# Ordering the first expert-tile loads on the sync queue against the shared-expert matmuls that read the memory beneath them

A Trainium2 kernel in raw Bass, reviewed for correctness before it was run.

## The reference

~~~python
import numpy as np
import jax
import jax.numpy as jnp
def _softmax(x, axis=-1):
    return jax.nn.softmax(x, axis=axis)
def _gelu(x):
    return jax.nn.gelu(x, approximate=True)
def _silu(x):
    return jax.nn.silu(x)
def _sigmoid(x):
    return jax.nn.sigmoid(x)
def _layernorm(x, axis=-1, eps=1e-05):
    m = jnp.mean(x, axis=axis, keepdims=True)
    v = jnp.var(x, axis=axis, keepdims=True)
    return (x - m) / jnp.sqrt(v + eps)
def _scatter_add(tgt, idx, src, axis=0):
    return tgt.at[idx].add(src)
def _segment_sum(src, seg, n):
    return jax.ops.segment_sum(src, seg, n)
kernel_name = 'mk_adaln_d1_jaxref_r8_c24b73'
def setup_inputs(seed: int=0):
    np.random.seed(seed)
    _w = jnp.asarray
    def _L0_attn_setup():
        import jax, jax.numpy as jnp
        import numpy as np
        B, S, D, H = (2, 256, 256, 16)
        HD = D // H
        key = jax.random.key(seed)
        kx, kq, kk, kv, ko = jax.random.split(key, 5)
        scale = 1.0 / np.sqrt(D)
        return {'x': jax.random.normal(kx, (B, S, D), dtype=jnp.float32), 'wq': jax.random.normal(kq, (D, D), dtype=jnp.float32) * scale, 'wk': jax.random.normal(kk, (D, D), dtype=jnp.float32) * scale, 'wv': jax.random.normal(kv, (D, D), dtype=jnp.float32) * scale, 'wo': jax.random.normal(ko, (D, D), dtype=jnp.float32) * scale}
    _L0_attn_in = _L0_attn_setup()
    def _L0_ffn_setup():
        import jax, jax.numpy as jnp
        import numpy as np
        HIDDEN = 256
        NUM_EXPERTS = 32
        TOP_K = 4
        D_MOE = 96
        D_SHARED = 512
        B, S = (1, 256)
        def _moe_forward(hidden_states, gate_w, gate_up_proj, down_proj, shared_gate_w, shared_up_w, shared_down_w, shared_expert_gate_w):
            Bb, Ss, d = hidden_states.shape
            x = hidden_states.reshape(-1, d)
            T = x.shape[0]
            router_logits = x @ gate_w.T
            routing_weights = jax.nn.softmax(router_logits.astype(jnp.float32), axis=-1)
            topk_w, topk_idx = jax.lax.top_k(routing_weights, TOP_K)
            topk_w = topk_w / (jnp.sum(topk_w, axis=-1, keepdims=True) + 1e-20)
            topk_w = topk_w.astype(x.dtype)
            comb = jnp.zeros((T, NUM_EXPERTS), x.dtype).at[jnp.arange(T)[:, None], topk_idx].add(topk_w)
            sh = jax.nn.silu(x @ shared_gate_w.T) * (x @ shared_up_w.T)
            shared_out = sh @ shared_down_w.T
            shared_gate = jax.nn.sigmoid(x @ shared_expert_gate_w.T)
            out0 = shared_gate * shared_out
            def body(acc, inp):
                gu_w, dn_w, w_e = inp
                gu = x @ gu_w.T
                gate, up = (gu[:, :D_MOE], gu[:, D_MOE:])
                h = jax.nn.silu(gate) * up
                y = h @ dn_w.T
                return (acc + w_e[:, None] * y, None)
            out, _ = jax.lax.scan(body, out0, (gate_up_proj, down_proj, comb.T))
            return out.reshape(Bb, Ss, d)
        key = jax.random.key(seed)
        ks = jax.random.split(key, 8)
        sc = 0.02
        return {'hidden_states': jax.random.normal(ks[0], (B, S, HIDDEN), jnp.float32), 'gate_w': jax.random.normal(ks[1], (NUM_EXPERTS, HIDDEN), jnp.float32) * sc, 'gate_up_proj': jax.random.normal(ks[2], (NUM_EXPERTS, 2 * D_MOE, HIDDEN), jnp.float32) * sc, 'down_proj': jax.random.normal(ks[3], (NUM_EXPERTS, HIDDEN, D_MOE), jnp.float32) * sc, 'shared_gate_w': jax.random.normal(ks[4], (D_SHARED, HIDDEN), jnp.float32) * sc, 'shared_up_w': jax.random.normal(ks[5], (D_SHARED, HIDDEN), jnp.float32) * sc, 'shared_down_w': jax.random.normal(ks[6], (HIDDEN, D_SHARED), jnp.float32) * sc, 'shared_expert_gate_w': jax.random.normal(ks[7], (1, HIDDEN), jnp.float32) * sc}
    _L0_ffn_in = _L0_ffn_setup()
    _L0_c = _w((lambda *s: np.random.randn(*s).astype(np.float32) * 0.05)(4, 256))
    _L0_wmod = _w((lambda *s: np.random.randn(*s).astype(np.float32) * 0.05)(256, 6 * 256) * 256 ** (-0.5))
    _d = {'L0_attn_x': _L0_attn_in['x'], 'L0_attn_wq': _L0_attn_in['wq'], 'L0_attn_wk': _L0_attn_in['wk'], 'L0_attn_wv': _L0_attn_in['wv'], 'L0_attn_wo': _L0_attn_in['wo'], 'L0_ffn_gate_w': _L0_ffn_in['gate_w'], 'L0_ffn_gate_up_proj': _L0_ffn_in['gate_up_proj'], 'L0_ffn_down_proj': _L0_ffn_in['down_proj'], 'L0_ffn_shared_gate_w': _L0_ffn_in['shared_gate_w'], 'L0_ffn_shared_up_w': _L0_ffn_in['shared_up_w'], 'L0_ffn_shared_down_w': _L0_ffn_in['shared_down_w'], 'L0_ffn_shared_expert_gate_w': _L0_ffn_in['shared_expert_gate_w'], 'L0_c': _L0_c, 'L0_wmod': _L0_wmod}
    _x0 = _d['L0_attn_x']
    _d['L0_attn_x'] = jax.random.normal(jax.random.fold_in(jax.random.key(seed), 1), (4, 512, 256), dtype=_x0.dtype)
    del _x0
    return _d
def reference(L0_attn_x, L0_attn_wq, L0_attn_wk, L0_attn_wv, L0_attn_wo, L0_ffn_gate_w, L0_ffn_gate_up_proj, L0_ffn_down_proj, L0_ffn_shared_gate_w, L0_ffn_shared_up_w, L0_ffn_shared_down_w, L0_ffn_shared_expert_gate_w, L0_c, L0_wmod):
    def _L0_attn_ref(x, wq, wk, wv, wo):
        import jax, jax.numpy as jnp
        import numpy as np
        B, S, D, H = (2, 256, 256, 16)
        HD = D // H
        bsz, seqlen, dim = x.shape
        xq = (x @ wq.T).reshape(bsz, seqlen, H, HD)
        xk = (x @ wk.T).reshape(bsz, seqlen, H, HD)
        xv = (x @ wv.T).reshape(bsz, seqlen, H, HD)
        scores = jnp.einsum('bqhd,bkhd->bhqk', xq, xk)
        probs = jax.nn.softmax(scores.astype(jnp.float32), axis=-1).astype(xq.dtype)
        out = jnp.einsum('bhqk,bkhd->bqhd', probs, xv).reshape(bsz, seqlen, dim)
        return out @ wo.T
    def _L0_ffn_ref(hidden_states, gate_w, gate_up_proj, down_proj, shared_gate_w, shared_up_w, shared_down_w, shared_expert_gate_w):
        import jax, jax.numpy as jnp
        import numpy as np
        HIDDEN = 256
        NUM_EXPERTS = 32
        TOP_K = 4
        D_MOE = 96
        D_SHARED = 512
        B, S = (1, 256)
        def _moe_forward(hidden_states, gate_w, gate_up_proj, down_proj, shared_gate_w, shared_up_w, shared_down_w, shared_expert_gate_w):
            Bb, Ss, d = hidden_states.shape
            x = hidden_states.reshape(-1, d)
            T = x.shape[0]
            router_logits = x @ gate_w.T
            routing_weights = jax.nn.softmax(router_logits.astype(jnp.float32), axis=-1)
            topk_w, topk_idx = jax.lax.top_k(routing_weights, TOP_K)
            topk_w = topk_w / (jnp.sum(topk_w, axis=-1, keepdims=True) + 1e-20)
            topk_w = topk_w.astype(x.dtype)
            comb = jnp.zeros((T, NUM_EXPERTS), x.dtype).at[jnp.arange(T)[:, None], topk_idx].add(topk_w)
            sh = jax.nn.silu(x @ shared_gate_w.T) * (x @ shared_up_w.T)
            shared_out = sh @ shared_down_w.T
            shared_gate = jax.nn.sigmoid(x @ shared_expert_gate_w.T)
            out0 = shared_gate * shared_out
            def body(acc, inp):
                gu_w, dn_w, w_e = inp
                gu = x @ gu_w.T
                gate, up = (gu[:, :D_MOE], gu[:, D_MOE:])
                h = jax.nn.silu(gate) * up
                y = h @ dn_w.T
                return (acc + w_e[:, None] * y, None)
            out, _ = jax.lax.scan(body, out0, (gate_up_proj, down_proj, comb.T))
            return out.reshape(Bb, Ss, d)
        return _moe_forward(hidden_states, gate_w, gate_up_proj, down_proj, shared_gate_w, shared_up_w, shared_down_w, shared_expert_gate_w)
    x = L0_attn_x
    mod = (_silu(L0_c) @ L0_wmod).reshape(L0_c.shape[0], 6, 1, -1)
    sa, ca, ga, sb, cb, gb = (mod[:, 0], mod[:, 1], mod[:, 2], mod[:, 3], mod[:, 4], mod[:, 5])
    ga = (2 * (ga >= 0) - 1) * jnp.maximum(jnp.abs(ga), 0.25)
    gb = (2 * (gb >= 0) - 1) * jnp.maximum(jnp.abs(gb), 0.25)
    h = _layernorm(x, axis=-1) * (1 + ca) + sa
    x = x + ga * _L0_attn_ref(h, L0_attn_wq, L0_attn_wk, L0_attn_wv, L0_attn_wo)
    h = _layernorm(x, axis=-1) * (1 + cb) + sb
    x = x + gb * _L0_ffn_ref(h, L0_ffn_gate_w, L0_ffn_gate_up_proj, L0_ffn_down_proj, L0_ffn_shared_gate_w, L0_ffn_shared_up_w, L0_ffn_shared_down_w, L0_ffn_shared_expert_gate_w)
    return x
_drawn_inputs = setup_inputs
def setup_inputs(seed=0):
    import zlib
    import numpy as np
    out = dict(_drawn_inputs(seed))
    spreads = {}
    factors = {'L0_ffn_gate_w': 8.0,
     'L0_ffn_gate_up_proj': 8.0,
     'L0_ffn_down_proj': 8.0,
     'L0_ffn_shared_gate_w': 8.0,
     'L0_ffn_shared_up_w': 8.0,
     'L0_ffn_shared_down_w': 8.0,
     'L0_ffn_shared_expert_gate_w': 8.0}
    for name, (base, spread) in spreads.items():
        noise = np.random.default_rng([zlib.crc32(name.encode()), seed]).standard_normal(out[name].shape)
        drawn = base * np.exp(spread * noise) if base else spread * noise
        out[name] = jnp.asarray(drawn.astype(out[name].dtype))
    for name, factor in factors.items():
        out[name] = (out[name] * factor).astype(out[name].dtype)
    return out
~~~

## The kernel before

This version failed with a data race:

~~~text
RaceCondition: Single-core race (core 0)
WRITE(xe) without proper synchronization with prior op READ(h2T) which is PE instruction #1086, but this WRITE is only synchronized with PE instructions through #1055. The current op is SDMA packets on HWDGE queue of SP (qSPDynamicHW) engines 0,1,2,3,4,5,6,7,8,9,10,11,12,13,14,15 (#270 on engine 0).
Prior Instruction I-4573 :  PE Matmult wait:S[misc5_free]>=6 out=[dt.float32@ps_set+1536:[[4096, 128], [1, 512]]] in=[dt.float32@h2T_set+2048:[[3072, 128], [1, 512]], dt.float32@sup_sb_set+384:[[1024, 128], [1, 128]]] start_tensor_calc=True stop_tensor_calc=False tile_size=(128, 128) tile_position=(0, 0) 
Current Instruction I-611 :  SP DMACopy out=[dt.float32@xe_set+3612:[[4128, 128], [1, 258]], R64[SP_bcreg0_lo:SP_bcreg0_hi]] in=[dt.float32@dispatched_set:R[SP_tmp_609][[258, 128], [1, 258]], R64[SP_bcreg0_lo:SP_bcreg0_hi]] queue=qSPDynamicHW mode=Copy oob_is_err=True cce_op=AluOpType.bypass single_packet=False ant_dge_precooked=True  update:S[xe_ld7]+=16
~~~

Parts that the change does not touch are left out, as marked.

~~~python
from contextlib import ExitStack
import concourse.bass as bass
from concourse import mybir
ALU = mybir.AluOpType
ACT = mybir.ActivationFunctionType
AXX = mybir.AxisListType.X
F32 = mybir.dt.float32
F32R = mybir.dt.float32r
I32 = mybir.dt.int32
U32 = mybir.dt.uint32
P = 128
B, S, D = 4, 512, 256
H, HD = 16, 16
KD = D // P
TJ = S // P
NT = B * TJ
G = 4
NG = H // G
E, TOPK, DM, DS = 32, 4, 96, 512
CAP = P + B * S
MT = B * S * TOPK // P + E
ROW = D + 2
SKIP = 1 << 20
NY = B * S * TOPK
EPS = 1e-5
XP = 8
YP = 4
CR = 8
WP = 6
BY_PE = (4, 6, 8, 10, 12, 14)
# ... lines 31 to 41 left out
class Turn:
    LEAD = ("TP0", "TP1", "QK0", "QK1", "QK2", "QK3", "V0", "V1", "MAX3")
    FIRST = {"MAX0": 0, "TP0": 1, "TP1": 3, "QK0": 5, "QK1": 7, "MAX1": 8, "MOD0": 9, "MOD1": 11, "V0": (13, 15),
             "MAX2": 16, "MODT": 17, "QK2": (19, 21), "QK3": (23, 25), "MAX3": 26, "V1": (27, 29), "NT0": 30, "NT1": 31}
    MIDDLE = {"MAX0": 0, "QK0": 1, "WO0": 3, "WO1": 5, "QK1": (7, 9), "MAX1": 10, "V0": (11, 13), "HT0": 14, "HT1": 15,
              "MAX2": 16, "LOG": 17, "QK2": (19, 21), "QK3": 23, "MAX3": 24, "RANK": 25, "V1": (27, 29), "NT0": 30, "NT1": 31}
    LAST = {"MAX0": 0, "WO0": 3, "WO1": 5, "MAX1": 8, "HT0": 12, "HT1": 13, "LOG": 15, "MAX2": 16, "RANK": 20}
    WHEN = {"NORM": (10, 11, 12, 13), "TOP": 18, "EXPERTS": 19, "SHIFT": 20, "EXPS": 21, "ONE": 21, "CHOICE": 22, "BEFORE": 23,
            "WEIGHTS": 25, "RANKED": 26, "SLOTS": 27, "ENDED": 28}
    WHEN_LAST = {"NORM": (10, 10, 11, 11), "TOP": 16, "EXPERTS": 16, "SHIFT": 16, "EXPS": 17, "ONE": 17, "CHOICE": 17, "BEFORE": 18,
# ... lines 52 to 83 left out
class Finish(Turn):
    CHAIN = {1: ("WO0", "WO1"), 6: ("HT0", "HT1"), 7: ("LOG",), 10: ("RANK", "CNT"), 15: ("TAB",)}
# ... lines 86 to 100 left out
class Late(Turn):
    BANKS = (4, 5, 0, 1)
    def __init__(self, b, used):
        super().__init__(b, {"late"}, used)
        s = B - 1
        self.shared = [f"SD0@{s - 1}", f"SD1@{s - 1}", f"SU0@{s}", f"SU1@{s}", f"SG2@{s}", f"SU2@{s}", f"SG3@{s}", f"SU3@{s}", f"SD0@{s}", f"SD1@{s}"]
        for n, name in enumerate(self.shared):
            self.take(name, self.BANKS[n % 4], used)
def adaln_moe_kernel(nc, x_in, wq, wk, wv, wo, gate, up, down, sgate, sup, sdown, c_in, wmod_in, out):
    ctx = ExitStack()
    with ctx:
        def sb(name, shape, dt=F32):
            return ctx.enter_context(nc.sbuf_tensor(name, shape, dt))
        def sem(name):
            return ctx.enter_context(nc.semaphore(name))
        def overlay(*stages):
            made, ends = [], []
            for specs in stages:
                with ExitStack() as here:
                    for name, shape, dt in specs:
                        made.append(here.enter_context(nc.sbuf_tensor(name, shape, dt)))
# ... lines 122 to 155 left out
        cT = sb("cT", [P, KD * B])
        ctmp = sb("ctmp", [P, KD * B])
        gtmp = sb("gtmp", [P, 2, D])
        pad_rows = sb("pad_rows", [P, ROW])
        bn = sb("bn", [P, NT, 6])
        mv = sb("mv", [P, NT, 2])
        rstd = sb("rstd", [P, NT])
        nmr = sb("nmr", [P, NT])
        mv2 = sb("mv2", [P, TJ, 2])
        nmr2 = sb("nmr2", [P, TJ])
        rstd2 = sb("rstd2", [P, TJ])
        veps = sb("veps", [P, NT])
        mhalf = sb("mhalf", [P, NT])
        max_q = sb("max_q", [P, 2, TJ, G])
        rsum = sb("rsum", [P, S // 32])
        iota_e, base_i = sb("iota_e", [P, E], I32), sb("base_i", [P, E], I32)
        iota_ef, base_f = sb("iota_ef", [P, E]), sb("base_f", [P, E])
        thr_i, thr_f = sb("thr_i", [P, NT], I32), sb("thr_f", [P, NT])
        tile_i, tile_f = sb("tile_i", [P, 1], I32), sb("tile_f", [P, 1])
        home = sb("home", [P, NT * TOPK], I32)
        tails = sb("tails", [P, NT, TOPK, 2])
        dest = sb("dest", [P, 2 * XP], I32)
        lg = sb("lg", [P, TJ, E + 1])
        v8 = sb("v8", [P, TJ, 8])
        i8 = sb("i8", [P, TJ, 8], U32)
        z4, s4, sgt = (sb(n, [P, TJ]) for n in ("z4", "s4", "sgt"))
        p4, e4 = sb("p4", [P, TJ, TOPK]), sb("e4", [P, TJ, TOPK])
        sg = sb("sg", [P, NT])
        before = sb("before", [P, TJ + 1, E])
        slot_f = sb("slot_f", [P, TJ * TOPK])
        slot_i = sb("slot_i", [P, TJ * TOPK], I32)
        ntile, ctile = sb("ntile", [P, E]), sb("ctile", [P, E])
        tcol = sb("tcol", [P, 6])
        tcol2 = sb("tcol2", [P, 2])
        ps = ctx.enter_context(nc.psum_tensor("ps", [P, 8, 512], F32))
        xs = nc.dram_tensor("dispatched", [E * CAP + P, ROW], F32, kind="Internal").ap()
        yk = nc.dram_tensor("results", [NY, D], F32, kind="Internal").ap()
        modd = nc.dram_tensor("modulation", [B, 4, D], F32, kind="Internal").ap()
        mod_ld, qkv_ld, w_ld, sh_ld = (sem(n) for n in ("mod_ld", "qkv_ld", "w_ld", "sh_ld"))
        up_ld = [sem(f"up_ld{i}") for i in range(2)]
        x_ld = [sem(f"x_ld{i}") for i in range(B)]
        pool_s, dve_s, consts = sem("pool_s"), sem("dve_s"), sem("consts")
        c_exp, c_ready, stats, rstd_s, nmr_s, modT_ps, modT_s = (
            sem(n) for n in ("c_exp", "c_ready", "stats", "rstd_s", "nmr_s", "modT_ps", "modT_s"))
        mod_rows_s, modd_s, mod_b_ld, wo_g_s, modT2_s = (sem(n) for n in ("mod_rows_s", "modd_s", "mod_b_ld", "wo_g_s", "modT2_s"))
        xn_ready = sem("xn_ready")
        misc_full = [sem(f"misc{m}_full") for m in range(6)]
        misc_free = [sem(f"misc{m}_free") for m in range(6)]
        q_clear, ones_ld = sem("q_clear"), sem("ones_ld")
        rows_ld = [sem(f"rows_ld{g}") for g in range(NG)]
        sc_full, max_done, maxrow = sem("sc_full"), sem("max_done"), sem("maxrow")
        st_full, exp_done, pv_done, o_free, oT_s = (sem(n) for n in ("st_full", "exp_done", "pv_done", "o_free", "oT_s"))
        stats2, pow_s, rstd2_s, tanh_s = sem("stats2"), sem("pow_s"), sem("rstd2_s"), sem("tanh_s")
        rows_done, ex_in, ex_out, chosen_s, slots_s = (
            sem(n) for n in ("rows_done", "ex_in", "ex_out", "chosen_s", "slots_s"))
        h2_norm, weights_s = (sem(n) for n in ("h2_norm", "weights_s"))
        disp = [sem(f"disp{j}") for j in range(TJ)]
        tcol_s, tab_s, pad_s = sem("tcol_s"), sem("tab_s"), sem("pad_s")
        xe_ld = [sem(f"xe_ld{i}") for i in range(XP)]
        t_full, t_done, u_full, esilu_s, hid_s, ht_full, ht_done, y_full, y_done = (
            sem(n) for n in ("t_full", "t_done", "u_full", "esilu_s", "hid_s", "ht_full", "ht_done", "y_full", "y_done"))
        y_out = [sem(f"y_out{i}") for i in range(YP)]
        comb_ld = [sem(f"comb_ld{i}") for i in range(NT)]
        sum_full, prod_s, x3_done, stored = (sem(n) for n in ("sum_full", "prod_s", "x3_done", "stored"))
        passed = sem("passed")
        SC, ST, O, MISC = (0, 1, 2), (3, 4, 7), 5, (6, 7, 0, 1, 2, 3)
        used = [0] * len(MISC)
        lead = Turn(-1, {"pre"}, used)
        turns = [Turn(0, {"att", "pre", "mod", "next"}, used)]
        for b in range(1, B):
            turns.append(Turn(b, {"att", "post", "fill"} if b == B - 1 else {"att", "pre", "post"} if b == B - 2 else
                              {"att", "pre", "post", "next"}, used))
        fin = Finish(B, used)
        turn_of = dict(zip(range(-1, B + 1), [lead, *turns, fin]))
        all_uses = list(used)
        late = Late(B + 1, used)
        PAIRS = MT // 2
        WO_G_AT = (18, 20, 22, 26)
        ONE = P // G - 1
        def apart(eng):
            eng.sem_inc(passed, 1)
        def full(eng, t, name):
            m, n = t.use(name)
            eng.wait_ge(misc_full[m], n + 1)
            return ps[:, MISC[m], :]
        def frees(ins, t, name):
            ins.then_inc(misc_free[t.use(name)[0]], 1)
        def written(eng, t, name):
            m, n = t.use(name)
            eng.wait_ge(misc_free[m], n + 1)
        def above(eng, sem_, value):
            if value > 0:
                eng.wait_ge(sem_, value)
        def shared_turn(name):
            return fin if name in fin.uses else late
        def h2_columns(s, k):
            return h2T[:, s, k, :] if s < B - 1 else h2T_late[:, k, :]
        def st_bank(b, g, n):
            if b == B - 1 and g >= 2:
                return (ST[0:2] + SC)[(16 * (g - 2) + n) % 5]
            return ST[(16 * NG * b + 16 * g + n) % 3]
        def head(g, i):
            return 2 * G * (g // 2) + 2 * i + g % 2
        block = ctx.enter_context(nc.Block())
        @block.sync
        def _(sp):
            sp.dma_start(cT[:, :].rearrange("p (k b) -> p k b", k=KD), c_in.rearrange("(k p) b -> p k b", p=P)).then_inc(mod_ld, 16)
            sp.dma_start(wmod[:, :, 0:2 * D], wmod_in[:, 0:2 * D].rearrange("(k p) n -> p k n", p=P)).then_inc(mod_ld, 16)
            for w_d, w_s in ((wq, wq_sb), (wk, wk_sb), (wv, wv_sb)):
                sp.dma_start(w_s[:, :, :], w_d.rearrange("(k p) n -> p k n", p=P)).then_inc(qkv_ld, 16)
            def place_rows(t, c, g):
                n = t.b + 1
                m, u = t.use(f"QK{c}")
                sp.wait_ge(misc_free[m], u + 1)
                above(sp, st_full, 64 * (n - 2) + 16 * g + 16 if n >= 2 else 0)
                rows = (q_rows, k_rows)[c % 2]
                for i in range(G):
                    at = 32 * i + HD * (g % 2)
                    sp.dma_start(rows[32 * i:32 * i + HD, n % 2, g, :], qk_raw[at:at + HD, c, :]).then_inc(rows_ld[g], 16)
            def max_rows(t, g):
                m, n = t.use(f"MAX{g}")
                sp.wait_ge(misc_free[m], n + 1)
                for qt in range(TJ):
                    sp.dma_start(q_rows[ONE:P:P // G, (t.b + (g + 1) // NG) % 2, (g + 1) % NG, qt * P:(qt + 1) * P],
                                 neg_max[G * qt:G * qt + G, :]).then_inc(maxrow, 16)
            def modulation_out():
                sp.wait_ge(mod_rows_s, 2)
                sp.dma_start(modd[:, :, :], mod_rows[:, :, :]).then_inc(modd_s, 16)
                sp.wait_ge(modd_s, 16)
                sp.dma_start(gate_b[:, :, :], modd[:, 0, :].partition_broadcast(P)).then_inc(mod_b_ld, 16)
                sp.dma_start(mod_b[:, :].rearrange("p (b n) -> p b n", b=B),
                             modd[:, 1:4, :].rearrange("b f d -> b (f d)").partition_broadcast(P)).then_inc(mod_b_ld, 16)
            def pad(first, last):
                for e in range(first, last):
                    sp.dma_start(xs[e * CAP:e * CAP + P, :], pad_rows[:, :]).then_inc(pad_s, 16)
            def turn(t):
                max_rows(t, 0)
                if t.pre:
                    place_rows(t, 0, 0)
                    place_rows(t, 0, 1)
                if t.mod:
                    place_rows(t, 1, 0)
                    place_rows(t, 1, 1)
                max_rows(t, 1)
                if t.mod:
                    modulation_out()
                elif t.pre:
                    place_rows(t, 1, 0)
                    place_rows(t, 1, 1)
                if t.pre:
                    pad(11 * t.b, 11 * t.b + 11)
                max_rows(t, 2)
                if t.pre:
                    for c in (2, 3):
                        for g in (2, 3):
                            place_rows(t, c, g)
                    max_rows(t, 3)
            sp.wait_ge(consts, 3)
            sp.wait_ge(q_clear, 1)
            sp.dma_start(k_rows[ONE:P:P // G, :, :, :].rearrange("p w g n -> p (w g n)"),
                         v_ext[0:G, :, :, :, :].rearrange("p w j h d -> p (w j h d)")).then_inc(ones_ld, 16)
            for g in range(NG):
                for c in range(2):
                    place_rows(lead, 2 * (g // 2) + c, g)
            sp.dma_start(wmod[:, :, 2 * D:6 * D], wmod_in[:, 2 * D:6 * D].rearrange("(k p) n -> p k n", p=P)).then_inc(w_ld, 16)
            for w_d, w_s in ((wo, wo_sb), (gate, gate_sb)):
                sp.dma_start(w_s[:, :, :], w_d.rearrange("(k p) n -> p k n", p=P)).then_inc(w_ld, 16)
            max_rows(lead, 3)
            for w_d, w_s in ((sgate, sgate_sb), (sup, sup_sb), (sdown, sdown_sb)):
                sp.dma_start(w_s[:, :, :], w_d.rearrange("(k p) n -> p k n", p=P)).then_inc(sh_ld, 16)
            for t in turns:
                turn(t)
            parts = 0
            def paced():
                above(sp, up_ld[parts % 2], 16 * (parts // 2))
            sp.wait_ge(pv_done, 4 * NG * B)
            n = E * 2 * DM // WP
            for k in range(KD):
                for w in range(WP):
                    paced()
                    sp.dma_start(up_sb[:, k * E * 2 * DM + w * n:k * E * 2 * DM + w * n + n],
                                 up[k * P:(k + 1) * P, w * n:w * n + n]).then_inc(up_ld[parts % 2], 16)
                    parts += 1
            for j in range(TJ):
                sp.wait_ge(disp[j], 16 * TOPK * (B - 1))
            n = E // 4 * D
            for w in range(4):
                paced()
                sp.dma_start(down_sb[:, w * n:w * n + n], down[:, w * n:w * n + n]).then_inc(up_ld[parts % 2], 16)
                parts += 1
            sp.wait_ge(pad_s, 16 * (E + 1))
            sp.wait_ge(tab_s, 1)
            for j in range(TJ):
                sp.wait_ge(disp[j], 16 * B * TOPK)
            written(sp, fin, f"SU3@{B - 3}")
            def load_pair(q, r):
                for half in range(2):
                    at = sp.value_load(tab[0:1, bass.ds(P + 2 * q + half, 1)], min_val=0, max_val=E * CAP)
                    sp.dma_start(xe[:, 2 * r + half, :], xs[bass.ds(at, P), :]).then_inc(xe_ld[r], 16)
            for r in range(XP):
                load_pair(r, r)
            with sp.Fori(1, PAIRS // XP, 1) as i:
                for r in range(XP):
                    sp.wait_ge(y_out[r % YP], 32 * (XP // YP * (i - 1) + r // YP + 1))
                    apart(sp)
                    load_pair(XP * i + r, r)
            for r in range(YP):
                sp.wait_ge(y_out[r], 32 * (PAIRS // YP))
            for t in range(NT):
                sp.dma_start(comb[:, t, :], yk[t * P * TOPK:(t + 1) * P * TOPK, :].rearrange(
                    "(p k) d -> p (k d)", k=TOPK)).then_inc(comb_ld[t], 16)
        @block.gpsimd
        def _(pool):
            st = Steps(pool, pool_s)
            st.did(pool.memset(ident[:, :], 0.0))
            st.did(pool.memset(ones[:, :], 1.0))
            st.did(pool.memset(upper[:, :], 1.0))
            st.did(pool.iota(iota_e[:, :], pattern=[[1, E]], base=0, channel_multiplier=0))
            st.did(pool.iota(base_i[:, :], pattern=[[CAP, E]], base=P, channel_multiplier=0))
            st.did(pool.iota(thr_i[:, :], pattern=[[P, NT]], base=0, channel_multiplier=0))
            st.did(pool.iota(tile_i[:, :], pattern=[[0, 1]], base=0, channel_multiplier=1))
            st.did(pool.iota(home[:, :], pattern=[[P * TOPK, NT], [1, TOPK]], base=0, channel_multiplier=TOPK))
            st.did(pool.memset(mhalf[:, :], -0.5))
            st.did(pool.memset(pad_rows[:, :], 0.0))
            st.did(pool.memset(before[:, TJ, :], 0.0))
            st.wait()
            st.did(pool.affine_select(out=ident[:, :], in_=ident[:, :], compare_op=ALU.not_equal, fill=1.0, base=0,
                                      pattern=[[-1, P]], channel_multiplier=1))
            st.did(pool.affine_select(out=upper[:, :], in_=upper[:, :], compare_op=ALU.is_gt, fill=0.0, base=0,
                                      pattern=[[1, P]], channel_multiplier=-1))
            st.did(pool.memset(pad_rows[:, D:D + 1], float(SKIP)))
            st.wait()
            pool.sem_inc(consts, 1)
            def deviations(lo, hi, turn):
                pool.wait_ge(stats, turn)
                st.then(pool.tensor_scalar(veps[:, lo:hi], mv[:, lo:hi, 1], EPS, None, ALU.add))
                pool.tensor_tensor(rstd[:, lo:hi], veps[:, lo:hi], mhalf[:, lo:hi], ALU.pow).then_inc(rstd_s, 1)
                pool.wait_ge(rstd_s, turn)
            deviations(0, TJ, 1)
            pool.memset(v_ext[:, :, :, :, :], 1.0).then_inc(consts, 1)
            pool.memset(k_rows[:, :, :, :], 0.0).then_inc(consts, 1)
            deviations(TJ, NT, 2)
            def deviations2(t):
                pool.wait_ge(stats2, t.b)
                pool.tensor_tensor(rstd2[:, :], veps[:, 0:TJ], mhalf[:, 0:TJ], ALU.pow).then_inc(pow_s, 1)
                pool.wait_ge(pow_s, t.b)
            def scale_and_shift(t):
                p = t.b - 1
                for k in range(KD):
                    full(pool, t, f"HT{k}")
                if p == 0:
                    pool.wait_ge(mod_b_ld, 32)
                for half in range(2):
                    two = h2[p % 2][:, 2 * half:2 * half + 2, 0:D]
                    st.then(pool.tensor_tensor(two, two, mod_b[:, (3 * p + 1) * D:(3 * p + 2) * D].unsqueeze(1).to_broadcast([P, 2, D]), ALU.mult))
                    st.did(pool.tensor_tensor(two, two, mod_b[:, 3 * p * D:(3 * p + 1) * D].unsqueeze(1).to_broadcast([P, 2, D]), ALU.add))
            def dispatch(t):
                p = t.b - 1
                pool.wait_ge(slots_s, p + 1)
                pool.wait_ge(weights_s, p + 1)
                for k in range(TOPK):
                    for j in range(TJ):
                        if k:
                            pool.wait_ge(disp[j], 64 * p + 16 * k)
                        st.then(pool.tensor_copy(h2[p % 2][:, j, D:D + 2], tails[:, bass.ds(TJ * p + j, 1), k, :]))
                        pool.indirect_dma_start(out=xs, out_offset=bass.IndirectOffsetOnAxis(
                            ap=slot_i[:, TOPK * j + k:TOPK * j + k + 1], axis=0), in_=h2[p % 2][:, j, :], in_offset=None).then_inc(disp[j], 16)
                    if k == 2 and t is turns[B - 1]:
                        deviations2(fin)
                for j in range(TJ):
                    pool.wait_ge(disp[j], 64 * p + 64)
            for t in turns[1:]:
                deviations2(t)
                scale_and_shift(t)
                dispatch(t)
            scale_and_shift(fin)
            dispatch(fin)
            with pool.Fori(0, PAIRS // XP, 1) as i:
                for r in range(XP):
                    pool.wait_ge(y_done, XP * i + r + 1)
                    apart(pool)
                    for half in range(2):
                        n = 2 * r + half
                        pool.indirect_dma_start(out=yk, out_offset=bass.IndirectOffsetOnAxis(
                            ap=dest[:, n:n + 1], axis=0), in_=y_sb[:, n % (2 * YP), :], in_offset=None,
                            bounds_check=NY - 1, oob_is_err=False).then_inc(y_out[r % YP], 16)
        @block.scalar
        def _(act):
            def load_x(b):
                act.dma_start(x[:, b * TJ * D:(b + 1) * TJ * D].rearrange("p (j d) -> p j d", d=D),
                              x_in[b].rearrange("(j p) d -> p j d", p=P)).then_inc(x_ld[b], 16)
            load_x(0)
            act.wait_ge(mod_ld, 32)
            act.activation(ctmp[:, :], cT[:, :], ACT.Exp, scale=-1.0).then_inc(c_exp, 1)
            for b in range(1, B):
                load_x(b)
            def normalise(t, js=range(TJ)):
                n = t.b + 1
                for j in js:
                    act.activation(xn[:, j, :], x[:, bass.ds((TJ * n + j) * D, D)], ACT.Identity,
                                   scale=rstd[:, bass.ds(TJ * n + j, 1)], bias=nmr[:, bass.ds(TJ * n + j, 1)]).then_inc(xn_ready, 1)
            def to_hT(t, name, n):
                k = int(name[2])
                frees(act.activation(hT[:, k, :], full(act, t, name), ACT.Identity,
                                     scale=modT[:, bass.ds((2 + k) * B + n, 1)], bias=modT[:, bass.ds(k * B + n, 1)]), t, name)
            def raw_qk(t, c):
                src = full(act, t, f"QK{c}")
                if c == 0:
                    for g in range(NG):
                        above(act, rows_ld[g], 128 * (t.b + 1))
                frees(act.activation(qk_raw[:, c, :], src, ACT.Copy), t, f"QK{c}")
            def values_out(t, m):
                src = full(act, t, f"V{m}")
                n = t.b + 1
                if n < 2:
                    act.wait_ge(ones_ld, 16)
                above(act, pv_done, 16 * (n - 1))
                frees(act.activation(v_ext[:, n % 2, 2 * m:2 * m + 2, :, 0:HD], src.rearrange("p (j h d) -> p j h d", j=2, d=HD), ACT.Copy),
                      t, f"V{m}")
            def negate_max(t, g):
                src = full(act, t, f"MAX{g}")
                above(act, maxrow, 64 * (NG * t.b + g + 1))
                frees(act.activation(neg_max[:, :], src[0:TJ * G, 0:P], ACT.Copy, scale=-1.0), t, f"MAX{g}")
            def copy_out(t, name, to, part=None):
                src = full(act, t, name)
                frees(act.activation(to, src if part is None else part(src), ACT.Copy), t, name)
            def second_norm(t, js):
                p = t.b - 1
                act.wait_ge(rstd2_s, p + 1)
                if p >= 2:
                    for j in range(TJ):
                        act.wait_ge(disp[j], 16 * TOPK * (p - 1))
                for j in js:
                    act.activation(h2[p % 2][:, j, 0:D], x[:, bass.ds((TJ * p + j) * D, D)], ACT.Identity,
                                   scale=rstd2[:, j:j + 1], bias=nmr2[:, j:j + 1]).then_inc(h2_norm, 1)
            def h2T_out(t, k):
                s = t.b - 1
                src = full(act, t, f"HT{k}")
                if s == 0:
                    act.wait_ge(modT2_s, 1)
                frees(act.activation(h2_columns(s, k), src, ACT.Identity, scale=modT2[:, bass.ds((2 + k) * B + s, 1)],
                                     bias=modT2[:, bass.ds(k * B + s, 1)]), t, f"HT{k}")
            def tanh_gate(s, c):
                name = f"SG{c}@{s}"
                t = shared_turn(name)
                src = full(act, t, name)
                k = 4 * s + c
                if k >= 2:
                    two = f"SU{(k - 2) % 4}@{(k - 2) // 4}"
                    written(act, shared_turn(two), two)
                act.activation(sh_tanh[:, c % 2, :], src, ACT.Tanh, scale=0.5).then_inc(tanh_s, 1)
            def expert_weights(t):
                act.wait_ge(ex_in, 2 * t.b)
                act.activation(ex[:, :, :], ex[:, :, :], ACT.Exp).then_inc(ex_out, 1)
                act.activation(sgt[:, :], lg[:, :, E], ACT.Exp, scale=-1.0).then_inc(ex_out, 1)
            def logits_out(t):
                copy_out(t, "LOG", lg[:, :, :],
                         lambda s: s[:, 0:TJ * 64].rearrange("p (j e) -> p j e", j=TJ)[:, :, 0:E + 1])
            def between(t, place):
                for g in (0, 2):
                    if t.at(f"MAX{g}", place):
                        negate_max(t, g)
                for k in range(KD):
                    if t.at(f"TP{k}", place):
                        to_hT(t, f"TP{k}", t.b + 1)
                    if t.at(f"NT{k}", place):
                        to_hT(t, f"NT{k}", t.b + 2)
                    if t.at(f"V{k}", place):
                        values_out(t, k)
                    if t.at(f"HT{k}", place):
                        h2T_out(t, k)
                for c in range(4):
                    if t.at(f"QK{c}", place):
                        raw_qk(t, c)
                for g in (1, 3):
                    if t.at(f"MAX{g}", place):
                        negate_max(t, g)
                if t.next and place in (18, 20, 22, 26):
                    normalise(turn_of[t.b + 1], [(18, 20, 22, 26).index(place)])
                if t.post:
                    norms = t.WHEN_LAST["NORM"] if t.fill else t.WHEN["NORM"]
                    if place in norms:
                        second_norm(t, [j for j in range(TJ) if norms[j] == place])
                    if t.at("LOG", place):
                        logits_out(t)
                    if t.now("EXPS", place):
                        expert_weights(t)
            def turn(t):
                for g in range(NG):
                    for u in range(16):
                        act.wait_ge(st_full, 64 * t.b + 16 * g + u + 1)
                        if u % 4 == 0:
                            above(act, pv_done, 16 * t.b + 4 * g + u // 4 - 1)
                        act.activation(probs[:, u % 8, :], ps[:, st_bank(t.b, g, u), :], ACT.Exp).then_inc(exp_done, 1)
                        if u % 2:
                            between(t, 8 * g + u // 2)
            def finish(t):
                for c in range(3):
                    tanh_gate(0, c)
                second_norm(t, range(TJ))
                tanh_gate(0, 3)
# ... lines 557 to 575 left out
            for t in turns:
                turn(t)
            finish(fin)
            def silu(q, r):
                act.wait_ge(u_full, q + 1)
# ... lines 581 to 615 left out
        def _(pe):
# ... lines 617 to 635 left out
            def project_qk(t, c, halves=(0, 1)):
                if c == 0:
                    for k in range(KD):
                        if t.b < 1:
                            written(pe, t, f"TP{k}")
                        else:
                            written(pe, turn_of[t.b - 1], f"NT{k}")
                bank = claim(t, f"QK{c}")
                w = (wq_sb, wk_sb)[c % 2]
# ... lines 645 to 668 left out
            def scoreT(b, g, n):
# ... lines 670 to 680 left out
                else:
                    if b == 0 and u == 2:
                        written(pe, lead, "V1")
                    above(pe, exp_done, 64 * b + u - 2)
                pe.matmul(ps[:, st_bank(b, g, n), :], k_rows[32 * i:32 * i + 32, b % 2, g, kt * P:(kt + 1) * P],
                          q_rows[32 * i:32 * i + 32, b % 2, g, :], start=True, stop=True, tile_position=(32 * i, 0)).then_inc(st_full, 1)
            def values(b, g, kt):
                pe.wait_ge(exp_done, 64 * b + 16 * g + 4 * kt + 4)
                if kt == 0:
                    above(pe, o_free, NG * b + g)
                    for m in range(2):
                        written(pe, turn_of[b - 1], f"V{m}")
                for i in range(G):
                    mm = pe.matmul(ps[32 * i:32 * i + 32, O, :], v_ext[:, b % 2, kt, head(g, i), :], probs[:, (4 * kt + i) % 8, :],
# ... lines 695 to 722 left out
            def logits(t):
                written(pe, t, "HT0")
                written(pe, t, "HT1")
                bank = claim(t, "LOG")
                for j in range(TJ):
# ... lines 728 to 744 left out
            def shared(name):
                t = shared_turn(name)
                s, c = int(name[4]), int(name[2])
                if name[1] == "D":
                    if c == 0:
                        written(pe, shared_turn(f"SU3@{s}"), f"SU3@{s}")
                    bank = claim(t, name)
                    for j in (2 * c, 2 * c + 1):
# ... lines 753 to 848 left out
            for t in turns[1:]:
                turn(t)
            finish(fin)
            for m in (0, 1, 2, 3):
                pe.wait_ge(misc_free[m], all_uses[m])
# ... lines 854 to 935 left out
        def _(dve):
# ... lines 937 to 982 left out
            def modulation(t, s):
# ... lines 984 to 986 left out
                if s == 0:
                    guarded_gate(mod_rows[:, 0, :], bank[0:B, 0:D])
                    frees(dve.tensor_copy(mod_rows[:, 1, :], bank[0:B, D:2 * D]), t, "MOD0")
                    st.wait()
                    written(dve, t, "MOD0")
                else:
                    guarded_gate(mod_rows[:, 3, :], bank[0:B, D:2 * D])
                    frees(dve.tensor_scalar(mod_rows[:, 2, :], bank[0:B, 0:D], 1.0, None, ALU.add), t, "MOD1")
                    st.wait()
                    written(dve, t, "MOD1")
                dve.sem_inc(mod_rows_s, 1)
            def gated_wo(b):
# ... lines 999 to 1003 left out
            def modulation_columns(t):
                bank = full(dve, t, "MODT")
                st.then(dve.tensor_copy(modT2[:, 0:KD * B], bank[:, 0:KD * B]))
                frees(dve.tensor_scalar(modT2[:, KD * B:], bank[:, KD * B:2 * KD * B], 1.0, None, ALU.add), t, "MODT")
                written(dve, t, "MODT")
                dve.sem_inc(modT2_s, 1)
            def residual(t, m):
# ... lines 1011 to 1013 left out
            def statistics2(t, m):
                p = t.b - 1
                written(dve, t, f"WO{m}")
                for j in (2 * m, 2 * m + 1):
                    st.did(dve.bn_stats(bn[:, j, :], x[:, bass.ds((TJ * p + j) * D, D)]))
# ... lines 1019 to 1028 left out
            def top_logits(t):
                written(dve, t, "LOG")
                for j in range(TJ):
                    st.did(dve.max(v8[:, j, :], lg[:, j, 0:E]))
# ... lines 1033 to 1073 left out
            def slots(t):
                written(dve, t, "RANK")
                st.did(dve.tensor_tensor(picked[:, :, :].rearrange("p (j k) e -> p j k e", k=TOPK),
                                          onehot[:, :, :].rearrange("p (j k) e -> p j k e", k=TOPK),
# ... lines 1078 to 1086 left out
            def tile_table(t):
                frees(dve.tensor_copy(cnt[:, :], full(dve, t, "CNT")[:, 0:E]), t, "CNT")
                written(dve, t, "CNT")
                over = gtmp[:, :, :].rearrange("p a e -> p (a e)").rearrange("p (e r) -> p e r", r=NT)
                st.then(dve.tensor_tensor(over, cnt[:, :].unsqueeze(2).to_broadcast([P, E, NT]),
# ... lines 1092 to 1110 left out
            def pack_table(t):
                frees(dve.tensor_copy(tabf[:, :], full(dve, t, "TAB")[0:1, 0:2 * P]), t, "TAB")
                written(dve, t, "TAB")
                four = tabf[:, 0:P].rearrange("o (w n) -> o w n", n=4)
                for n in (2, 1, 0):
# ... lines 1116 to 1119 left out
            def shared(name):
# ... lines 1121 to 1127 left out
                elif name[1] == "U":
                    gate_of = f"SG{c}@{s}"
                    written(dve, shared_turn(gate_of), gate_of)
                    if s == 0 and c == 0:
                        for g in range(NG):
                            dve.wait_ge(rows_ld[g], 128 * B)
                    frees(dve.tensor_tensor(sh_hidT[:, c, :], sh_tanh[:, c % 2, :], bank, ALU.mult), t, name)
                else:
# ... lines 1136 to 1143 left out
                    st.wait()
                    written(dve, t, name)
                    two = x[:, (TJ * s + 2 * c) * D:(TJ * s + 2 * c + 2) * D]
                    st.then(dve.tensor_tensor(two, two, gtmp[:, :, :].rearrange("p j d -> p (j d)"), ALU.add))
# ... lines 1148 to 1251 left out
            for t in turns:
                turn(t)
            finish(fin)
            def columns_out(q, r):
                dve.wait_ge(t_full, q + 1)
# ... lines 1257 to 1296 left out
def kernel(**inputs):
# ... lines 1298 to 1313 left out
    args = [nc.dram_tensor(k, v.shape, _mybir.dt.from_np(v.dtype), kind="ExternalInput").ap() for k, v in arrays.items()]
    out = nc.dram_tensor("out", (B, S, D), _mybir.dt.float32, kind="ExternalOutput").ap()
# ... lines 1316 to 1319 left out
~~~

## The change

`xe`, the ring of sixteen dispatched-token tiles, shares SBUF with `h2T`, the transposed activations of the first three batches that the shared expert reads. The sync engine starts filling the ring while the shared expert still runs, so expert tiles are present early. The early pairs start once the shared up-projection of batch `B - 3` is evacuated. The last pair of the first round, which reaches into the columns of batch `B - 2`, additionally waits until that batch's last up-projection has been evacuated.

~~~diff
--- before.py
+++ after.py
@@ -352,8 +352,10 @@
                 for half in range(2):
                     at = sp.value_load(tab[0:1, bass.ds(P + 2 * q + half, 1)], min_val=0, max_val=E * CAP)
                     sp.dma_start(xe[:, 2 * r + half, :], xs[bass.ds(at, P), :]).then_inc(xe_ld[r], 16)
             for r in range(XP):
+                if r == XP - 1:
+                    written(sp, fin, f"SU3@{B - 2}")
                 load_pair(r, r)
             with sp.Fori(1, PAIRS // XP, 1) as i:
                 for r in range(XP):
                     sp.wait_ge(y_out[r % YP], 32 * (XP // YP * (i - 1) + r // YP + 1))
~~~

## The check

The check is the build for the chip, then a run in the instruction-level simulator with its race detector on. The run must end, and the outputs must be finite and agree with the reference within bounds. The ways it can end:

A. it passes
B. a data race: two accesses to the same memory (SBUF, PSUM or DRAM) that nothing orders, a PSUM bank conflict among them
C. a semaphore race: a wait that different increments can meet, or an increment or clear that is not ordered with a wait and can change what the wait sees
D. deadlock or hang: instructions wait on each other for ever, whether the build finds the cycle, the simulator stops, or the run times out
E. NaN or inf turns up in an output or on the way
F. wrong values: finite, but they differ from the reference by more than the check allows
G. a read of memory that was never written or still holds another tile's data, or an access out of bounds
H. the build refuses the kernel: no space, an operand or instruction that the hardware rules do not allow, or a check of the builder such as low-precision accumulation
I. the chip stops the program with an error

## The review, before the run

**The reported conflict.** The write starts at `xe` element 3612 of a 4128-element row. One slot is `ROW` = 258 elements, so this is slot 14, meaning `r = 7, half = 0`. The read is `h2T` element 2048 of 3072, which is `s = 2, k = 0`. With `sup_sb` offset 384 (c = 3) and output in bank 3 = `MISC[5]`, it is the first matmul of `SU3@2`. The old wait covered only `SU3@1`.

**Does the new wait reach the last reader?** `written(sp, fin, "SU3@2")` waits on `misc_free[5]`. The matmul's own claim was `misc5_free>=6`, so the wait is for 7. That increment rides on the DVE `tensor_tensor` that evacuates `SU3@2`, after the bank's full signal, hence after the `k = 1` matmul as well. The Trainium skill's page "TensorE: Matmul & The Clock Gate" says matmuls finish in program order, so earlier `SG`/`SU` reads of batch 2 are covered too. Later names are `SG0@3`, `SG1@3` and the late list. The `SG`/`SU` names of batch 3 read `h2T_late` through `h2_columns`, and `SD` names use `sh_hidT`.

**Are slots 14 and 15 the only ones that need it?** Slot 13 ends at 3612. Had it or an earlier slot overlapped batch 2, the detector would have stopped earlier: either on that DMA, or on a batch-2 matmul following it. The queue issues slots in order and about thirty PE instructions separate #1055 from #1086, so the test had real opportunity. Batch 2 therefore starts under slot 14. Slot 15 lies just above and still inside `h2T`. Both belong to `r == XP - 1`, and the wait precedes both halves.

**Other buffers under slots 0 to 13.** These loads were issued while the shared expert was working. A scratch buffer that it reuses for every batch would probably have conflicted already. Dispatch is closed by `disp[j] >= 16 * B * TOPK`, padding by `pad_s`, the table by `tab_s`.

**Name lookup.** The late list begins with `SD0@2`, and `shared_turn` knows only `fin` and `late`. `SU3@2` is not in the late list, so it is in `fin.uses` and `fin.use` finds it.

**Deadlock.** SP now stalls before pair 7. `SU3@2` belongs to `fin`; its operands are already loaded and the `TAB` chain has passed. The PE issues `finish(fin)` before its expert loop, and DVE calls `finish(fin)` before `columns_out`. Neither should need pair 7 by then. Pairs 0 to 6 are already queued. No cycle is visible, though parts of `finish` are not shown.

**Semaphores.** Uses of one misc bank are serial because each claim waits for the previous free. `misc_free[5]` therefore climbs in order, and the SP wait has the same form as the existing `SU3@1` wait.

**Loop reuse.** `PAIRS` = 48 and `XP` = 8, so six rounds. Pair 8(i−1)+r is use number 2(i−1)+r//4+1 of `y_out[r % 4]`, at 32 per pair, which matches the wait. The final 32·12 also matches. Later rounds write slots 14 and 15 only after the new wait, in SP order.

**Expert buffers near `xe`.** Any that share the rest of `h2T` should be written after PE expert matmuls or by DVE after `finish`, both behind `SU3@2`.

**Numerics and build.** One extra semaphore wait changes no value, shape or allocation.

**Least trusted place.** The overlay layout is hidden, and the earlier run stopped at slot 14. The expert loop, the late shared work and the combine loads into `comb` have not been seen under this layout. A second race there is the main risk.

Chances: A 72%, B 15%, C 2%, D 4%, E 1%, F 3%, G 2%, H 1%, I 0%.

Forecast: A

## The result

The version passed the check. It also gave the right result on a Trainium2 chip.

## Why

**What raced before.** The reported write starts at element 3612 of an `xe` row of 4128. A slot holds 258 elements, so this is slot 14, half 0 of pair 7. The reported read starts at element 2048 of an `h2T` row of 3072, which is batch 2, `k = 0`. Its weights start at column 384 and its output goes to bank 3, so it is the first matmul of `SU3@2`. The only wait on the shared expert stood for `SU3@1`, which covered the PE through #1055. The read was #1086.

**What orders it now.** `written(sp, fin, f"SU3@{B - 2}")` stands before `load_pair(r, r)` when `r == XP - 1`. It waits for `misc_free` to pass the count of that use. The matmul waited for `misc5_free>=6`, so the SP waits for 7. That increment is attached to the DVE instruction `frees(dve.tensor_tensor(sh_hidT[:, c, :], sh_tanh[:, c % 2, :], bank, ALU.mult), t, name)`. Its `bank` is set in lines left out; by the pattern of the other uses it comes from `full`, which waits for the bank to be full. Both matmuls of `SU3@2` are then over, and so are the batch-2 matmuls before them on the PE. Batch 3 does not read this memory: `h2_columns` returns `h2T_late` when `s` is `B - 1`.

**Why one pair is enough.** Slot 14 overlaps batch 2, and the earlier run reported no conflict for slot 13. If batch 2 began below slot 14, slot 13 would hold some of it and should have been reported first. So slot 14 starts at or below element 2048 of `h2T` and ends above it. Slot 15 then starts between elements 2049 and 2306 and ends by 2564, inside batch 2. Both slots are the halves of pair 7, and both follow the new wait. The slots just below fall under earlier batches, which the `SU3@1` wait covers. The passing run agrees with this.

**The loop.** `MT` is 96, so `PAIRS` is 48 and there are six rounds of eight. Later rounds write slots 14 and 15 after the new wait in SP order. Each also waits for `y_out[r % YP]`, where pair 8(i−1)+r is use 2(i−1)+r//4+1, at 32 per use. This equals the coded `32 * (XP // YP * (i - 1) + r // YP + 1)`.

**No deadlock.** In code order, DVE calls `finish(fin)` before `columns_out` is defined and used, and `SU3@2` is a use of `fin`. The evacuation that the SP waits for should therefore precede the DVE's expert work, though the body of `finish` is left out; the run did end. Pairs 0 to 6 are already issued when the SP stops.

**Slips that would break it (not run).**
- The wait placed after `load_pair(r, r)` leaves slot 14 as before.
- Waiting for an `SG` use of batch 2 that comes before `SU3@2` leaves the reported matmul unordered.
- Guarding only `half == 1` leaves slot 14 open.
- Naming batch `B - 1` would ask `fin` for a use that is in the `late` list, so the turn would have to be `late`. Whether that wait stalls depends on lines left out.

**Not settled.** The overlay is left out, so what lies under the lowest slots is not visible. The pass shows only that no unordered access was found there. The run also does not show what the stall of pair 7 costs in time.

## On a chip

The version gave the right result on a Trainium2 chip, so nothing is open on values for that run. A right result is weaker evidence of ordering than the detector's pass, because an unordered write may happen to land late enough; this rests on the code's use of semaphores, and no page or run shown measures it for this kernel.

## The review in hindsight

The forecast was right. The deciding step was turning the report's offsets into names: "this is slot 14, meaning `r = 7, half = 0`", and the read as "the first matmul of `SU3@2`". It then followed the awaited increment to the DVE evacuation and checked through `h2_columns` that no later batch reads `h2T`.

One statement was given without its work. "Slot 15 lies just above and still inside `h2T`" does hold: the review had just found that batch 2 starts under slot 14, so slot 14 starts at or below element 2048 and slot 15 ends by 2564. Only this arithmetic was left unsaid. The remark that thirty PE instructions gave the test "real opportunity" adds little. The stronger ground, which the review also gave, is that the queue issues slot 13 before slot 14, and the report named slot 14.

The deadlock paragraph was hedged where lines are left out, which was fair.

## What to carry to other kernels

When a race report names two overlaid buffers, convert both offsets into slot, batch and use before judging the new wait. Then check that the wait covers the last access to the overlapped piece on each engine that reads or writes it, and that every slot touching that piece comes after it in the issuing engine's order. Slots issued earlier without a report help to fix where the overlap begins, even when the allocation is not visible.
